# A change to a kernel

A Trainium2 kernel in raw Bass. Each change is traced through the code before it is run; then its result is given, and at the end why.

## The inputs

The reference program's inputs, by name, type and shape:

~~~text
x: float32 [12500, 64]
src: int32 [400000]
dst: int32 [400000]
edge_attr_64: float32 [400000, 64]
edge_weight1: float32 [400000, 1]
L0_gnn_Wl: float32 [64, 64]
L0_gnn_bl: float32 [64]
L0_gnn_Wn: float32 [64, 64]
L0_gnn_bn: float32 [64]
L1_gnn_W1: float32 [64, 64]
L1_gnn_as1: float32 [4, 16]
L1_gnn_ad1: float32 [4, 16]
L1_gnn_ae1: float32 [4, 16]
L1_gnn_We1: float32 [64, 1]
L1_gnn_b1: float32 [64]
L1_gnn_W2: float32 [64, 64]
L1_gnn_as2: float32 [4, 16]
L1_gnn_ad2: float32 [4, 16]
L1_gnn_ae2: float32 [4, 16]
L1_gnn_We2: float32 [64, 1]
L1_gnn_b2: float32 [64]
L1_gnn_gamma: float32 [64]
L1_gnn_beta: float32 [64]
~~~

## The kernel

This version passes the check below. Parts that the changes do not touch are left out, as marked.

~~~python
import concourse.bass as bass
from concourse import mybir
from contextlib import ExitStack
P = 128
N = 12500
E = 400000
D = 64
H, C = 4, 16
CHUNK = E // P
G = 25
GROUPS = CHUNK // G
# ... lines 12 to 17 stand in the diff
ROW = ACC + H
PROJ = ROW + H
PARTS = 5
JC = NJ // PARTS
NB = 4
HALF = PAIRS // 2
LO = 128
HI = -(-N // LO)
# ... lines 26 to 31 left out
I32 = mybir.dt.int32
# ... lines 33 to 41 left out
class Memory:
    def __init__(self, nc, ctx, ins):
        def sb(name, shape, dt=F32):
            return ctx.enter_context(nc.sbuf_tensor(name, shape, dt))
        def dram(name, shape, dt=F32):
            return nc.dram_tensor(name, shape, dt).ap()
# ... lines 48 to 53 stand in the diff
        self.edge_w = dram("edge_w_ordered", (E,))
        self.edge_attr = dram("edge_attr_ordered", (D, CHUNK, P))
        self.relu_table = dram("relu_table", (N, D))
        self.edge_sums = dram("edge_sums", (E, D))
        self.att_table = dram("att_table", (N, ROW))
        self.adst_table = dram("adst_table", (N, H))
        self.adst_edges = dram("adst_edges", (E, H))
        self.edge_rows = dram("edge_rows", (E, ROW))
        self.counts = dram("counts", (HI * LO + 1, 1))
        self.ident = sb("ident", [P, P])
        self.ones = sb("ones", [P, P])
        self.head_mask = sb("head_mask", [D, H])
        self.before = sb("before", [P, P])
        self.unordered = sb("unordered", [1, 1], I32)
        self.w_edge = sb("w_edge", [D + 1, D])
        self.w_node = sb("w_node", [D, D])
        self.w_att = [sb(f"w_att{i}", [D, D]) for i in range(2)]
        self.heads = [sb(f"heads{i}", [D, 4]) for i in range(2)]
        self.place = [sb(f"place{i}", [D, PROJ]) for i in range(2)]
        self.w_ext = [sb(f"w_ext{i}", [D, PROJ]) for i in range(2)]
        self.we_prod = [sb(f"we_prod{i}", [D, P]) for i in range(2)]
        self.c_edge = [sb(f"c_edge{i}", [P, H]) for i in range(2)]
        self.rows = sb("rows", [NP, 5, D])
        self.w_mean = sb("w_mean", [P, 1])
        self.keep = sb("keep", [P, CHUNK])
        self.ends = sb("ends", [P, 2], I32)
        self.cont = sb("cont", [ACC, P])
        self.through = sb("through", [ACC, P])
        self.chunk_end = sb("chunk_end", [P, 1])
        self.fix_from = sb("fix_from", [P, 1], U32)
        self.fix_to = sb("fix_to", [P, 1], U32)
        self.first_dst = sb("first_dst", [P, 1], U32)
        self.last_row = sb("last_row", [NP, NJ], U32)
        self.start_row = sb("start_row", [NP, NJ], U32)
        self.dst_hi = sb("dst_hi", [P, CHUNK], BF16)
        self.dst_lo = sb("dst_lo", [P, CHUNK], BF16)
        self.one_hot = sb("one_hot", [P, 2, G, HI + LO], BF16)
        self.stat = sb("stat", [P, 4, NJ])
        self.cols = sb("cols", [P, 8, D])
        self.chunk_tmp = sb("chunk_tmp", [P, 6, P])
        self.x_nodes = sb("x_nodes", [NP, NJ, D])
        self.h_nodes = sb("h_nodes", [NP, NJ, D])
        self.aside = sb("aside", [NP, NJ, H])
        self.aself = sb("aself", [NP, NJ, H])
# ... lines 98 to 103 stand in the diff
        for s in shape:
            size *= s
        v = (self.work if of is None else of)[0:parts, at:at + size]
        if dt is not F32:
            v = v.bitcast(dt)
        names = "abcd"[:len(shape)]
        if len(shape) > 1:
# ... lines 111 to 138 stand in the diff
    dve.drain()
# ... lines 140 to 148 left out
    dve.wait_ge(std_ready, nth)
# ... lines 150 to 153 left out
def standard_deviation(nc, act, stat, cols, std_wanted, std_ready, nth):
    act.wait_ge(std_wanted, nth)
    nc.scalar.activation(stat[0:NP, 2, cols], stat[0:NP, 2, cols], ACT.Sqrt).then_inc(std_ready, 1)
def setup(nc, m, ctx):
    ins = m.ins
    def sem(name):
        return ctx.enter_context(nc.semaphore(name))
    weights_in = sem("weights_in")
    x_in = [sem(f"x_in{c}") for c in range(PARTS)]
    mean_ready = sem("mean_ready")
    centred = sem("centred")
# ... lines 165 to 175 left out
    sq = m.area(0, NJ, D, parts=NP, of=m.stream)
    dst_all = m.area(0, CHUNK, dt=I32)
    falls = m.area(CHUNK, CHUNK)
    seam = m.area(2 * CHUNK, 2, dt=I32)
    fall = m.cols[:, 0, 0:1]
    ps_falls = m.psum[:, 0:1]
    with nc.Block() as blk:
        @blk.sync
        def _(sp):
# ... lines 185 to 190 left out
            for to, what in ((m.src, ins["src"]), (m.dst, ins["dst"]), (m.edge_w, ins["edge_weight1"].rearrange("e o -> (e o)"))):
# ... lines 192 to 199 left out
        def _(pe):
# ... lines 201 to 203 left out
        def _(pool):
# ... lines 205 to 210 left out
        def _(act):
# ... lines 212 to 240 left out
        def _(dve):
# ... lines 242 to 267 left out
                nc.vector.scalar_tensor_tensor(h, h, 0.0, along(rstd[:, part(c)], 2, D), ALU.max, ALU.mult).then_inc(table_ready, 1)
            dve.wait_ge(falls_summed, 1)
            nc.vector.tensor_copy(m.unordered[:, :], ps_falls[0:1, :])
            dve.drain()
def order_edges(nc, m):
    ins = m.ins
    names = ["loaded", "cursor_cleared", "tile_ready", "spread", "cursor_in", "cursor_ready", "cursor_out", "counts_in",
             "totals_ready", "before_ready", "bases_ready", "bases_out", "base_in", "attr_in", "flipped", "record_ready",
             "record_out", "record_in", "unflipped", "attr_ready", "attr_out", "record_used", "stored"]
    sems = {n: nc.alloc_semaphore(name=f"order_{n}") for n in names}
    (loaded, cursor_cleared, tile_ready, spread, cursor_in, cursor_ready, cursor_out, counts_in, totals_ready,
     before_ready, bases_ready, bases_out, base_in, attr_in, flipped, record_ready, record_out, record_in, unflipped,
     attr_ready, attr_out, record_used, stored) = (sems[n] for n in names)
    dst, src = (m.area(k * CHUNK, CHUNK, dt=I32) for k in range(2))
    weight, rank = (m.area(k * CHUNK, CHUNK) for k in (2, 3))
    at = 4 * CHUNK
    lanes, same, later = (m.area(at + k * P, P) for k in range(3))
    at += 3 * P
    record = m.area(at, ROW)
    at += ROW
    index, place = (m.area(at + k, 1, dt=U32) for k in range(2))
    dst_col, cursor, total, after, new = (m.area(at + 2 + k, 1) for k in range(5))
    at += 8
    counts, bases, node_ones = (m.area(at + k * NJ, NJ, parts=NP) for k in range(3))
    at += 3 * NJ
    attr = m.area(at, P, parts=D)
    at += P
    zeros = m.area(at, NJ, parts=NP)
# ... lines 296 to 299 left out
    cursors = m.counts[0:N, :]
    cursors_v = cursors.rearrange("(p j) o -> p (j o)", p=NP)
    records = m.edge_rows.rearrange("(p f) c -> p f c", p=P)
    inputs = ((dst, ins["dst"]), (src, ins["src"]), (weight, ins["edge_weight1"].rearrange("e o -> (e o)")))
    outputs = ((m.dst, dst), (m.src, src), (m.edge_w, weight))
    with nc.Block() as blk:
        @blk.sync
        def _(sp):
# ... lines 308 to 310 left out
            sp.dma_start(cursors_v, zeros).then_inc(cursor_cleared, 16)
# ... lines 312 to 315 left out
            sp.dma_start(attr, ins["edge_attr"][:, 0, :]).then_inc(attr_in, 16)
            with sp.Fori(1, CHUNK) as f:
                sp.wait_ge(flipped, f)
                sp.sem_inc(m.turn, 1)
                sp.dma_start(attr, ins["edge_attr"][:, bass.ds(f, 1), :].rearrange("k f p -> k (f p)")).then_inc(attr_in, 16)
            sp.wait_ge(record_out, 16 * CHUNK)
            with sp.Fori(0, CHUNK) as f:
                sp.dma_start(record, records[:, bass.ds(f, 1), :].rearrange("p f c -> p (f c)")).then_inc(record_in, 16)
                sp.wait_ge(attr_ready, f + 1)
                sp.sem_inc(m.turn, 1)
                sp.dma_start(m.edge_attr[:, bass.ds(f, 1), :].rearrange("k f p -> k (f p)"), attr).then_inc(attr_out, 16)
                sp.wait_ge(attr_out, 16 * (f + 1))
                sp.wait_ge(record_used, f + 1)
                sp.sem_inc(m.turn, 1)
            for to, what in outputs:
                sp.dma_start(to.rearrange("(p f) -> p f", p=P), what).then_inc(stored, 16)
            sp.wait_ge(stored, 48)
        @blk.gpsimd
        def _(pool):
            rows = bass.IndirectOffsetOnAxis(index, 0)
            pool.wait_ge(cursor_cleared, 16)
            with pool.Fori(0, CHUNK) as f:
                pool.wait_ge(tile_ready, f + 1)
                pool.sem_inc(m.turn, 1)
                pool.indirect_dma_start(cursor, None, cursors, rows).then_inc(cursor_in, 16)
                pool.wait_ge(cursor_ready, f + 1)
                pool.sem_inc(m.turn, 1)
                pool.indirect_dma_start(cursors, bass.IndirectOffsetOnAxis(place, 0), new, None,
                                        bounds_check=N - 1, oob_is_err=False).then_inc(cursor_out, 16)
                pool.wait_ge(cursor_out, 16 * (f + 1))
                pool.sem_inc(m.turn, 1)
            pool.wait_ge(bases_out, 16)
            with pool.Fori(0, CHUNK) as f:
                pool.wait_ge(tile_ready, f + CHUNK + 1)
                pool.sem_inc(m.turn, 1)
                pool.indirect_dma_start(cursor, None, cursors, rows).then_inc(base_in, 16)
                pool.wait_ge(record_ready, f + 1)
                pool.sem_inc(m.turn, 1)
                pool.indirect_dma_start(m.edge_rows, bass.IndirectOffsetOnAxis(place, 0), record, None).then_inc(record_out, 16)
        @blk.tensor
        def _(pe):
# ... lines 357 to 361 left out
            with pe.Fori(0, CHUNK) as f:
                pe.wait_ge(tile_ready, f + CHUNK + 1)
                pe.wait_ge(attr_in, 16 * (f + 1))
                pe.sem_inc(m.turn, 1)
                nc.tensor.transpose(ps_rows, attr, m.ident[0:D, 0:D]).then_inc(flipped, 1)
            with pe.Fori(0, CHUNK) as f:
                pe.wait_ge(record_in, 16 * (f + 1))
                pe.sem_inc(m.turn, 1)
                nc.tensor.transpose(ps_attr, record[:, 0:D], m.ident[:, :]).then_inc(unflipped, 1)
        @blk.vector
        def _(dve):
# ... lines 373 to 377 left out
            with dve.Fori(0, CHUNK) as f:
# ... lines 379 to 401 left out
                dve.sem_inc(m.turn, 1)
# ... lines 403 to 412 left out
            with dve.Fori(0, CHUNK) as f:
# ... lines 414 to 417 left out
                nc.vector.tensor_copy(record[:, D + 1:D + 2], src[:, bass.ds(f, 1)])
                nc.vector.tensor_copy(record[:, D + 2:D + 3], weight[:, bass.ds(f, 1)])
                nc.vector.tensor_copy(new, rank[:, bass.ds(f, 1)])
# ... lines 421 to 428 left out
                dve.sem_inc(m.turn, 1)
            with dve.Fori(0, CHUNK) as f:
                dve.wait_ge(record_in, 16 * (f + 1))
                nc.vector.tensor_copy(dst[:, bass.ds(f, 1)], record[:, D:D + 1])
                nc.vector.tensor_copy(src[:, bass.ds(f, 1)], record[:, D + 1:D + 2])
                nc.vector.tensor_copy(weight[:, bass.ds(f, 1)], record[:, D + 2:D + 3])
# ... lines 435 to 437 left out
        def _(act):
            with act.Fori(0, CHUNK) as f:
                act.wait_ge(unflipped, f + 1)
                act.sem_inc(m.turn, 1)
                nc.scalar.copy(attr, ps_attr).then_inc(attr_ready, 1)
    nc.clear_and_free_semaphores([sems[n] for n in names])
    nc.all_engine_barrier()
def message_edges(nc, m, ctx, unordered):
    ins = m.ins
    def sem(name):
# ... lines 448 to 453 stand in the diff
    terms_free = sem("terms_free")
    rows_ready = sem("rows_ready")
    stored = [sem(f"stored{k}") for k in range(2)]
# ... lines 457 to 472 left out
    ranges_in = sem("ranges_in")
# ... lines 474 to 483 stand in the diff
    dst_all = m.area(at, CHUNK, dt=I32)
# ... lines 485 to 500 stand in the diff
    wsum = m.cols[:, 2, 0:1]
    fix = m.cols[:, 1, 0:4]
    ends_b = m.chunk_tmp[:, 0:2, 0:ACC]
    last = m.chunk_tmp[0:ACC, 2, :]
# ... lines 505 to 511 left out
    with nc.Block() as blk:
        @blk.sync
# ... lines 514 to 540 stand in the diff
            with sp.If(unordered < 1):
                stream(ins["edge_attr"])
            with sp.If(unordered > 0):
                stream(m.edge_attr)
            sp.wait_ge(adst_cleared, 16)
# ... lines 546 to 559 stand in the diff
                                        bass.IndirectOffsetOnAxis(m.first_dst[:, :], 0)).then_inc(fix_in, 16)
            with pool.Fori(0, QUADS) as i:
# ... lines 562 to 568 stand in the diff
            nc.tensor.matmul(ps_ends[:, 0, :], ends_b[:, 0, :], m.ident[:, :], start=True, stop=True)
# ... lines 570 to 573 left out
            nc.tensor.matmul(ps_w, m.ones[:, :], wsum, start=True, stop=True).then_inc(products_ready, 1)
# ... lines 575 to 593 stand in the diff
                pe.wait_ge(hot, nth)
                for t in range(G):
# ... lines 596 to 613 stand in the diff
                for half, (lo, hi) in enumerate(SPLIT):
                    act.wait_ge(projected, READY + 2 * g + half + 1)
# ... lines 616 to 627 stand in the diff
                act.dma_start(m.counts[0:1, :], zeros[0:1, 0:1]).then_inc(counts_out, 16)
                act.wait_ge(counts_out, 32)
                act.dma_start(count, m.counts[1:N + 1, :].rearrange("(p j) o -> p (j o)", p=NP)).then_inc(ranges_in, 16)
                act.dma_start(start, m.counts[0:N, :].rearrange("(p j) o -> p (j o)", p=NP)).then_inc(ranges_in, 16)
            act.wait_ge(zeros_ready, 1)
# ... lines 633 to 640 stand in the diff
                nc.vector.memset(attr[k][D:D + 1], 1.0)
            nc.vector.memset(zeros, 0.0)
            nc.vector.memset(m.one_hot[:, :, 0:2, :], 0.0)
            nc.vector.memset(keeps[:, :, 0:1], 0.0)
            dve.drain()
# ... lines 646 to 651 stand in the diff
            dve.drain()
            dve.sem_inc(keep_ready, 1)
            for k, f in enumerate((0, CHUNK - 1)):
# ... lines 655 to 671 left out
            nc.vector.tensor_copy(lanes, m.chunk_tmp[:, 5, :].bitcast(I32))
            nc.vector.tensor_single_scalar(ew_all.bitcast(I32), dst_all, LO.bit_length() - 1, ALU.logical_shift_right)
            dve.drain()
            nc.vector.tensor_copy(m.dst_hi[:, :], ew_all.bitcast(I32))
            dve.drain()
            nc.vector.tensor_single_scalar(ew_all.bitcast(I32), dst_all, LO - 1, ALU.bitwise_and)
            dve.drain()
            nc.vector.tensor_copy(m.dst_lo[:, :], ew_all.bitcast(I32))
# ... lines 680 to 684 left out
            nc.vector.tensor_copy(last, ps_ends[:, 1, :])
# ... lines 686 to 688 left out
            nc.vector.tensor_tensor(m.cont[:, 1:P], ps_ends[:, 0, 1:P], last[:, 0:P - 1], ALU.is_equal)
            nc.vector.tensor_tensor(m.through[:, :], ps_ends[:, 0, :], last, ALU.is_equal)
# ... lines 691 to 694 left out
            nc.vector.tensor_copy(terms[:, :, 0:1], sums[1][:, :, G:W])
# ... lines 696 to 702 stand in the diff
                dve.drain()
                nc.vector.tensor_copy(terms[:, :, 0:1], sums[k][:, :, G:W]).then_inc(terms_free, 1)
            def make_hot(slot, group, nth):
                dve.wait_ge(counted, nth)
                nc.vector.tensor_tensor(hi_hot[:, slot], along(m.dst_hi[:, bass.ds(group * G, G)], 2, HI),
# ... lines 708 to 719 stand in the diff
                nc.vector.tensor_scalar(run_count, run_count, ps_before, None, ALU.add).then_inc(counts_ready, 1)
# ... lines 721 to 732 left out
            run_halves(dve, first, between, scan)
# ... lines 734 to 742 left out
class Projection:
    def __init__(self, nc, m, sem):
        at = 2 * NJ * ROW
        self.nc, self.m = nc, m
        self.flipped = [m.area(at + k * NB * NP, NB, NP, parts=D) for k in range(2)]
# ... lines 748 to 757 left out
    def tensor(self, pe, rows, weight, cols):
        before = self.parts["pe"] * (JC // NB)
        self.parts["pe"] += 1
        product = self.product(cols)
        def flip(b):
            for q in range(NB):
                last = self.nc.tensor.transpose(self.flipped_ps[b % 2][:, q, :], rows[:, b * NB + q, :], self.m.ident[0:NP, 0:NP])
            last.then_inc(self.flipped_ready, 1)
        def multiply(b):
            pe.wait_ge(self.flipped_out, before + b + 1)
            for q in range(NB):
                j = b * NB + q
                last = self.nc.tensor.matmul(product[:, j // 5, j % 5, :], self.flipped[b % 2][:, q, :], weight,
# ... lines 771 to 781 left out
        before = self.parts["act"] * (JC // NB)
# ... lines 783 to 786 left out
    def wait_product(self, eng, who):
        self.parts[who] += 1
        eng.wait_ge(self.product_ready, self.parts[who])
class AttentionTable:
    def __init__(self, nc, m, sem, layer, projection):
        self.nc, self.m, self.layer, self.projection = nc, m, layer, projection
        self.table = m.area(NJ * ROW, NJ, ROW, parts=NP)
# ... lines 794 to 798 left out
        self.first = m.cols[:, 7, 0:H]
    def vector(self, dve, c):
# ... lines 801 to 803 left out
        table, aside, aself = self.table[:, part(c), :], m.aside[:, part(c), :], m.aself[:, part(c), :]
        nc.vector.tensor_copy(table.rearrange("p (a j) c -> p a j c", j=5), product[:, :, :, 0:ROW])
        nc.vector.tensor_copy(aside.rearrange("p (a j) c -> p a j c", j=5), product[:, :, :, ROW:PROJ]).then_inc(self.projection.product_taken, 1)
# ... lines 807 to 817 left out
    def gpsimd(self, pool):
        m = self.m
        for j in range(NJ):
            if j % JC == 0:
                pool.wait_ge(self.part_ready, j // JC + 1)
            pool.indirect_dma_start(m.adst_edges, bass.IndirectOffsetOnAxis(m.start_row[:, j:j + 1], 0),
                                    m.aside[:, j, :], None, bounds_check=E - 1, oob_is_err=False).then_inc(self.starts_out, 16)
        pool.wait_ge(self.out, 16 * (PARTS + 1))
        pool.indirect_dma_start(self.first, None, m.adst_table,
                                bass.IndirectOffsetOnAxis(m.first_dst[:, :], 0)).then_inc(self.first_in, 16)
    def sync(self, sp):
        m = self.m
        for c in range(PARTS):
            sp.wait_ge(self.part_ready, c + 1)
            sp.dma_start(m.att_table.rearrange("(p j) c -> p j c", p=NP)[:, part(c), :], self.table[:, part(c), :]).then_inc(self.out, 16)
# ... lines 833 to 835 left out
        sp.dma_start(m.adst_edges.rearrange("(p f) h -> p f h", p=P)[:, 0, :], self.first).then_inc(self.first_out, 16)
        sp.wait_ge(self.out, 16 * (PARTS + 1))
        sp.wait_ge(self.first_out, 16)
def message_nodes(nc, m, ctx):
    def sem(name):
        return ctx.enter_context(nc.semaphore(f"nodes_{name}"))
# ... lines 842 to 850 left out
    std_ready = sem("std_ready")
# ... lines 852 to 858 stand in the diff
    fix = m.cols[:, 0, :]
    ps_tail = m.psum[0:D, 3072:3072 + P]
    ps_carry = m.psum[:, 3584:3584 + D]
    with nc.Block() as blk:
        @blk.gpsimd
        def _(pool):
            pool.indirect_dma_start(fix, None, m.edge_sums,
                                    bass.IndirectOffsetOnAxis(m.fix_from[:, :], 0)).then_inc(fix_in, 16)
            pool.wait_ge(fix_ready, 1)
            pool.indirect_dma_start(m.edge_sums, bass.IndirectOffsetOnAxis(m.fix_to[:, :], 0), fix, None,
# ... lines 869 to 871 left out
            for j in range(NJ):
                pool.indirect_dma_start(agg[:, j, :], None, m.edge_sums, bass.IndirectOffsetOnAxis(m.last_row[:, j:j + 1], 0),
                                        bounds_check=E - 1, oob_is_err=False).then_inc(m.node_in[j // JC], 16)
            table.gpsimd(pool)
        @blk.tensor
        def _(pe):
# ... lines 878 to 885 left out
        def _(act):
# ... lines 887 to 891 left out
        def _(sp):
            table.sync(sp)
        @blk.vector
        def _(dve):
            nc.vector.tensor_copy(tail[:, 0:D], last_sums[:, :, G]).then_inc(tail_ready, 1)
# ... lines 897 to 909 left out
            nc.vector.tensor_tensor(m.x_nodes[:, :, :], m.x_nodes[:, :, :], along(m.rows[:, 0, :], 1, NJ), ALU.add)
            dve.drain()
            for c in range(PARTS):
# ... lines 913 to 922 left out
                table.vector(dve, c)
def attention_edges(nc, m, ctx, layer):
    ins = m.ins
    def sem(name):
# ... lines 927 to 932 stand in the diff
    scores_ready = sem("scores_ready")
# ... lines 934 to 936 left out
    stored = [sem(f"stored{k}") for k in range(2)]
    W = G + 1
    at = 0
    def take(*shape):
        nonlocal at
        v = m.area(at, *shape)
        for s in shape[1:]:
            shape = (shape[0] * s,)
        at += shape[0]
# ... lines 946 to 952 stand in the diff
    weight_in = [take(G) for _ in range(2)]
    adst_s = take(H, W)
    adst = [take(H, W) for _ in range(2)]
    keep = take(H, W)
    reset = take(H, W)
    score = take(H, W)
    raw = take(H, G)
    edge_term = take(H, G)
    args = take(2, H, W)
# ... lines 962 to 967 stand in the diff
    def by_head(v):
        return v.rearrange("p (h c) g -> p h c g", h=H)
    with nc.Block() as blk:
        @blk.sync
        def _(sp):
            def load_idx(q, g):
                sp.dma_start(m.idx[:, q, :], src_v[:, bass.ds(g * G, G)]).then_inc(m.idx_in[q], 16)
# ... lines 975 to 1009 stand in the diff
            def lay_out(k, g, n):
                keep_g = along(m.keep[:, bass.ds(g * G, G)], 1, H)
                nc.scalar.activation(keep[:, :, 1:W], keep_g, ACT.Copy)
# ... lines 1013 to 1026 stand in the diff
                act.wait_ge(rows_ready, g + 1)
# ... lines 1028 to 1040 stand in the diff
            nc.vector.memset(reset[:, :, 0:1], NEG)
            nc.vector.memset(args[:, 0, :, 0:1], NEG)
            nc.vector.memset(adst[1][:, :, G:W], 0.0)
            nc.vector.memset(maxima[1][:, :, G:W], NEG)
# ... lines 1045 to 1056 stand in the diff
                nc.vector.tensor_tensor(edge_term, along(weight_in[k], 1, H), along(m.c_edge[layer][:, :], 2, G), ALU.mult)
                dve.drain()
                dve.wait_ge(laid_out, g + 1)
                nc.vector.tensor_tensor_scan(flat(adst[k]), flat(keep), flat(adst_s), 0.0, ALU.mult, ALU.add)
# ... lines 1061 to 1068 stand in the diff
                nc.vector.tensor_tensor_scan(flat(maxima[k]), flat(reset), flat(score), 0.0, ALU.add, ALU.max)
                dve.drain()
                nc.vector.tensor_tensor(args[:, 0, :, 1:W], maxima[k][:, :, 0:G], reset[:, :, 1:W], ALU.add)
                nc.vector.tensor_tensor(args[:, 1, :, 1:W], score[:, :, 1:W], maxima[k][:, :, 1:W], ALU.subtract)
                dve.drain()
# ... lines 1074 to 1085 stand in the diff
        return ctx.enter_context(nc.semaphore(f"nodes{layer}_{name}"))
    fix_in = sem("fix_in")
# ... lines 1088 to 1106 left out
    table = None if final else AttentionTable(nc, m, sem, layer + 1, projection)
    W = G + 1
    last_sums = m.area(0, ACC, W)
    last_max = m.area(2 * ACC * W, H, W)
    rows_n = m.area(0, NJ, ROW, parts=NP)
    rows_s = m.area(NJ * ROW, NJ, ROW, parts=NP)
    sq = m.area(NJ * ROW, NJ, D, parts=NP)
    feats = m.area(0, NJ, D, parts=NP, of=m.stream)
# ... lines 1115 to 1123 left out
    with nc.Block() as blk:
        @blk.gpsimd
        def _(pool):
            pool.indirect_dma_start(fix, None, m.edge_rows,
                                    bass.IndirectOffsetOnAxis(m.fix_from[:, :], 0)).then_inc(fix_in, 16)
# ... lines 1129 to 1139 left out
        def _(pe):
# ... lines 1141 to 1146 left out
            def add_up(k, source, ready):
                for c in range(PARTS):
                    pe.wait_ge(ready, c + 1)
                    for q in range(JC // NB):
                        j = c * JC + q * NB
                        last = nc.tensor.matmul(ps_sum[k], m.ones[0:NP, 0:NP], source[:, j:j + NB, :].rearrange("p j c -> p (j c)"),
                                                start=(j == 0), stop=(j == NJ - NB))
                last.then_inc(sums_spread, 1)
# ... lines 1155 to 1160 left out
        def _(act):
# ... lines 1162 to 1178 left out
        def _(sp):
            sp.wait_ge(tail_ready, 1)
            sp.dma_start(rows_s, m.att_table.rearrange("(p j) c -> p j c", p=NP)).then_inc(self_in, 16)
# ... lines 1182 to 1189 left out
        def _(dve):
# ... lines 1191 to 1225 left out
            nc.vector.memset(rows_n[:, :, ACC:ROW], NEG).then_inc(cleared, 1)
# ... lines 1227 to 1244 left out
            for c in range(PARTS):
                J = part(c)
                dve.wait_ge(m.node_in[c], 16 * JC * (layer + 2))
# ... lines 1248 to 1265 left out
                nc.vector.tensor_tensor(feats[:, J, :], feats[:, J, :], along(m.rows[:, 1 + layer, :], 1, JC), ALU.add).then_inc(feats_ready, 1)
# ... lines 1267 to 1278 left out
            nc.vector.tensor_scalar(scale, scale, 1.0 / N, BN_EPS, ALU.mult, ALU.add).then_inc(std_wanted, 1)
# ... lines 1280 to 1284 left out
            for c in range(PARTS):
# ... lines 1286 to 1294 left out
                else:
                    nc.vector.tensor_tensor(f, f, along(m.rows[:, 4, :], 1, JC), ALU.add).then_inc(projection.rows_ready, 1)
# ... lines 1297 to 1300 left out
def build(nc, ins, out):
    ctx = ExitStack()
    with ctx:
        m = Memory(nc, ctx, ins)
        setup(nc, m, ctx)
        unordered = nc.values_load(m.unordered[0:1, 0:1], min_val=0, max_val=2 * P,
                                   skip_runtime_bounds_check_because="it is a sum of 2 * P zeros and ones")
# ... lines 1308 to 1311 left out
        for layer in range(2):
# ... lines 1313 to 1337 left out
~~~

## The check

Each version is built for the chip and then run in the instruction-level simulator with its race detector on. The run must end, and the outputs must be finite and agree with the reference within bounds. A version can fail by a data race, a semaphore race, a deadlock, NaN or inf, wrong values, a read of memory that it has not written, or a refusal by the build. The simulator fills memory that was never written with NaN and refuses most reads of bytes that still belong to an earlier tile.

## Change 1, to the kernel above

~~~diff
--- before.py
+++ after.py
@@ -12,6 +12,10 @@
 PAIRS = GROUPS // 2
 QUADS = GROUPS // 4
 AHEAD = 4
+FEW = G - 1
+ROWS = P // 2
+LOADS = 32
+QHALF = QUADS // 2
 NP, NJ = 125, 100
 HC = C + 1
 ACC = H * HC
@@ -48,6 +52,7 @@
         self.ins = ins
         self.node_in = [ctx.enter_context(nc.semaphore(f"node_in{c}")) for c in range(PARTS)]
         self.idx_in = [ctx.enter_context(nc.semaphore(f"idx_in{q}")) for q in range(AHEAD)]
+        self.row_idx_in = [ctx.enter_context(nc.semaphore(f"row_idx_in{a}")) for a in range(2)]
         self.turn = ctx.enter_context(nc.semaphore("turn"))
         self.src = dram("src_ordered", (E,), I32)
         self.dst = dram("dst_ordered", (E,), I32)
@@ -98,6 +103,7 @@
         self.work = sb("work", [P, 16000])
         self.stream = sb("stream", [P, 2 * G * P])
         self.idx = sb("idx", [P, AHEAD, G], U32)
+        self.row_idx = sb("row_idx", [1, 2, P], I32)
         self.psum = ctx.enter_context(nc.psum_tensor("psum", [P, 4096], F32))
     def area(self, at, *shape, parts=P, dt=F32, of=None):
         size = 1
@@ -111,28 +117,35 @@
             v = v.rearrange("p (" + " ".join(names) + ") -> p " + " ".join(names),
                             **{n: s for n, s in zip(names, shape)})
         return v
-def run(eng, body):
-    with eng.Fori(0, PAIRS) as i:
-        for k in range(2):
-            body(k, 2 * i + k, i)
-    body(0, 2 * PAIRS, PAIRS)
 def idx_loads(q, passes):
     return 16 * passes * (QUADS + (q == 0))
 def run_quads(eng, body):
     with eng.Fori(0, QUADS) as i:
         for q in range(AHEAD):
             body(q, 4 * i + q, i)
-    body(0, 4 * QUADS, QUADS)
-def run_halves(eng, first, between, second, close=None):
-    for start, end, body in ((0, HALF, first), (HALF, PAIRS, second)):
+    body(0, 4 * QUADS, QUADS, last=True)
+def run_halves(eng, first, between, second):
+    for start, end, body in ((0, QHALF, first), (QHALF, QUADS, second)):
         with eng.Fori(start, end) as i:
-            for k in range(2):
-                body(k, 2 * i + k, i)
-            if close is not None:
-                close(i)
+            for q in range(AHEAD):
+                body(q, 4 * i + q, i)
         if start == 0:
             between()
-    second(0, 2 * PAIRS, PAIRS)
+    second(0, 4 * QUADS, QUADS, last=True)
+def alone(q):
+    return q % 2 == 0
+def tiles_of(q, last):
+    return G if last or not alone(q) else FEW
+def tiles_before(q, i, last):
+    k = q % 2
+    return (2 * i + q // 2) * (FEW if k == 0 else G) + tiles_of(q, last)
+def fetch_rows(nc, m, sp, rows, table, a, lo, done):
+    for start in range(lo, lo + ROWS, LOADS):
+        _, nodes = nc.values_load_multi_w_load_instructions(
+            m.row_idx[0:1, a, start:start + LOADS], engines=[mybir.EngineType.SP], min_val=0, max_val=N - 1,
+            skip_runtime_bounds_check_because="they are numbers of nodes")
+        for e, node in enumerate(nodes):
+            sp.dma_start(rows[start + e:start + e + 1, FEW, :], table[bass.ds(node, 1), :]).then_inc(done, 16)
 def layer_norm(nc, dve, x, y, sq, stat, cols, std_wanted, std_ready, nth):
     total, mean, var, rstd = (stat[0:NP, i, cols] for i in range(4))
     nc.vector.tensor_reduce(total, x, AX.X, ALU.add)
@@ -448,6 +461,7 @@
         return ctx.enter_context(nc.semaphore(f"l0_{name}"))
     attr_in = [sem(f"attr_in{k}") for k in range(2)]
     gathered = [sem(f"gathered{k}") for k in range(2)]
+    rows_in = [sem(f"rows_in{a}") for a in range(2)]
     projected = sem("projected")
     relued = sem("relued")
     scanned = sem("scanned")
@@ -474,10 +488,8 @@
     fix_in = sem("fix_in")
     W = G + 1
     attr = [m.area(k * G * P, G, P, parts=D + 1, of=m.stream) for k in range(2)]
-    rows_g = [m.area(k * G * D, G, D) for k in range(2)]
-    at = 2 * G * D
-    zeros = m.area(at, 500)
-    at += G * D
+    rows_g = [m.area(q * G * D, G, D) for q in range(AHEAD)]
+    at = AHEAD * G * D
     keeps = m.area(at, D, W)
     at += D * W
     sums = [m.area(at + k * D * W, D, W) for k in range(2)]
@@ -485,16 +497,19 @@
     ew_all = m.area(at + CHUNK, CHUNK)
     at += 2 * D * W
     rows_out = [m.area(at + k * G * D, G, D) for k in range(2)]
+    at += 2 * G * D
+    zeros = m.area(at, 500)
     SPLIT = ((0, 13), (13, G))
     proj = m.psum[:, 0:13 * D]
     terms = m.psum[:, 1024:1024 + D * W].rearrange("p (c g) -> p c g", c=D)
     BANK = 8
-    READY = 4
+    READY = 8
     lanes = m.psum[:, 3072:3072 + LO]
     ps_count = m.psum[0:HI, 3584:3584 + LO]
     ps_before = m.psum[0:HI, 3584 + LO:3584 + LO + 1]
     src_v = m.src.bitcast(U32).rearrange("(p f) -> p f", p=P)
     dst_v = m.dst.rearrange("(p f) -> p f", p=P)
+    row_v = m.src.rearrange("(p f) -> f p", p=P)
     out_v = m.edge_sums.rearrange("(p f) c -> p f c", p=P)
     hi_hot, lo_hot = m.one_hot[:, :, :, 0:HI], m.one_hot[:, :, :, HI:HI + LO]
     ends_f = m.cols[:, 0, 0:2]
@@ -514,27 +529,48 @@
         def _(sp):
             def load_idx(q, g):
                 sp.dma_start(m.idx[:, q, :], src_v[:, bass.ds(g * G, G)]).then_inc(m.idx_in[q], 16)
+            def load_row_idx(a, g):
+                sp.dma_start(m.row_idx[:, a, :], row_v[bass.ds(g * G + FEW, 1), :]).then_inc(m.row_idx_in[a], 16)
             for q in range(AHEAD):
                 load_idx(q, q)
+            for a in range(2):
+                load_row_idx(a, 2 * a)
             sp.dma_start(dst_all, dst_v).then_inc(dst_in, 16)
             sp.dma_start(ew_all, m.edge_w.rearrange("(p f) -> p f", p=P)).then_inc(ew_in, 16)
             def stream(edge_attr):
                 def load_attr(k, g):
                     sp.dma_start(attr[k][0:D], edge_attr[:, bass.ds(g * G, G), :]).then_inc(attr_in[k], 16)
                 def more_idx(q, i):
-                    sp.wait_ge(gathered[q % 2], 16 * G * (2 * i + q // 2 + 1))
+                    sp.wait_ge(gathered[q % 2], 16 * tiles_before(q, i, False))
                     sp.sem_inc(m.turn, 1)
                     load_idx(q, 4 * i + q + AHEAD)
                 def more_attr(q, i):
                     sp.wait_ge(projected, READY + 2 * (4 * i + q + 1))
                     sp.sem_inc(m.turn, 1)
                     load_attr(q % 2, 4 * i + q + 2)
+                def more_rows(q, i):
+                    a = q // 2
+                    if alone(q):
+                        sp.wait_ge(m.row_idx_in[a], 16 * (i + 1))
+                        sp.sem_inc(m.turn, 1)
+                    fetch_rows(nc, m, sp, rows_g[2 * a], m.relu_table, a, 0 if alone(q) else ROWS, rows_in[a])
                 for k in range(2):
                     load_attr(k, k)
-                with sp.Fori(0, QUADS - 1) as i:
+                for q in range(AHEAD):
+                    more_rows(q, 0)
+                for a in range(2):
+                    load_row_idx(a, 4 + 2 * a)
+                with sp.Fori(0, QUADS - 2) as i:
                     for q in range(AHEAD):
                         more_idx(q, i)
                         more_attr(q, i)
+                        more_rows(q, i + 1)
+                        if not alone(q):
+                            load_row_idx(q // 2, 4 * i + q + 7)
+                for q in range(AHEAD):
+                    more_idx(q, QUADS - 2)
+                    more_attr(q, QUADS - 2)
+                    more_rows(q, QUADS - 1)
                 more_idx(0, QUADS - 1)
                 for q in range(3):
                     more_attr(q, QUADS - 1)
@@ -546,14 +582,13 @@
         @blk.gpsimd
         def _(pool):
             nc.gpsimd.iota(m.chunk_tmp[:, 5, :].bitcast(I32), pattern=[[1, LO]], base=0, channel_multiplier=0).then_inc(lanes_ready, 1)
-            def body(q, g, i):
-                k = q % 2
+            def body(q, g, i, last=False):
                 pool.wait_ge(m.idx_in[q], 16 * (i + 1))
-                pool.wait_ge(projected, READY + 2 * (4 * i + q) - 2)
+                pool.wait_ge(projected, 2 * (4 * i + q) + 2)
                 pool.sem_inc(m.turn, 1)
-                for t in range(G):
-                    pool.indirect_dma_start(rows_g[k][:, t, :], None, m.relu_table,
-                                            bass.IndirectOffsetOnAxis(m.idx[:, q, t:t + 1], 0)).then_inc(gathered[k], 16)
+                for t in range(tiles_of(q, last)):
+                    pool.indirect_dma_start(rows_g[q][:, t, :], None, m.relu_table,
+                                            bass.IndirectOffsetOnAxis(m.idx[:, q, t:t + 1], 0)).then_inc(gathered[q % 2], 16)
             def between():
                 pool.wait_ge(counts_out, 32)
                 pool.indirect_dma_start(fix[:, 0:1], None, m.counts,
@@ -562,7 +597,7 @@
                 for q in range(AHEAD):
                     body(q, 4 * i + q, i)
             between()
-            body(0, 4 * QUADS, QUADS)
+            body(0, 4 * QUADS, QUADS, last=True)
         @blk.tensor
         def _(pe):
             pe.wait_ge(parts_ready, 1)
@@ -575,19 +610,22 @@
             for slot in range(2):
                 zero = m.one_hot[:, slot, 0, :]
                 nc.tensor.matmul(ps_count, zero[:, 0:HI], zero[:, HI:HI + LO], start=(slot == 0), stop=False).then_inc(counted, 1)
-            def project(k, g, n):
-                pe.wait_ge(attr_in[k], 16 * (n + 1))
+            def project(q, g, i, last=False):
+                k = q % 2
+                pe.wait_ge(attr_in[k], 16 * (2 * i + q // 2 + 1))
                 for half, (lo, hi) in enumerate(SPLIT):
                     pe.wait_ge(relued, 2 * g + half + 1)
                     for t in range(lo, hi):
                         nc.tensor.matmul(proj[:, (t - lo) * D:(t - lo + 1) * D], attr[k][:, t, :], m.w_edge[:, :],
                                          start=(t - lo) % BANK == 0, stop=False)
                     if half == 0:
-                        pe.wait_ge(gathered[k], 16 * G * (n + 1))
+                        pe.wait_ge(gathered[k], 16 * tiles_before(q, i, last))
+                        if alone(q) and not last:
+                            pe.wait_ge(rows_in[q // 2], 16 * P * (i + 1))
                     for t in range(lo, hi, BANK):
                         end = min(t + BANK, hi)
                         last_one = nc.tensor.matmul(proj[:, (t - lo) * D:(end - lo) * D], m.ident[:, :],
-                                                    rows_g[k][:, t:end, :].rearrange("p g c -> p (g c)"),
+                                                    rows_g[q][:, t:end, :].rearrange("p g c -> p (g c)"),
                                                     start=False, stop=True)
                     last_one.then_inc(projected, 1)
             def count_up(slot, nth, close=False):
@@ -596,18 +634,20 @@
                     done = nc.tensor.matmul(ps_count, hi_hot[:, slot, t, :], lo_hot[:, slot, t, :],
                                             start=False, stop=close and t == G - 1)
                 done.then_inc(counts_closed if close else counted, 1)
-            def first(k, g, n):
-                project(k, g, n)
+            def first(q, g, i):
+                project(q, g, i)
                 for slot in range(2):
                     count_up(slot, 2 * g + slot + 1)
             def between():
-                count_up(0, GROUPS, close=True)
+                for nth in range(8 * QHALF + 1, GROUPS + 1):
+                    count_up((nth - 1) % 2, nth, close=nth == GROUPS)
                 pe.wait_ge(totals_ready, 1)
                 nc.tensor.matmul(ps_before, m.before[0:HI, 0:HI], run_count[:, LO - 1:LO], start=True, stop=True).then_inc(before_ready, 1)
             run_halves(pe, first, between, project)
         @blk.scalar
         def _(act):
-            def body(k, g, n):
+            def body(q, g, i, last=False):
+                k = q % 2
                 act.wait_ge(scanned, g + 1)
                 nc.scalar.activation(keeps[:, :, 1:W], along(m.keep[:, bass.ds(g * G, G)], 1, D), ACT.Copy)
                 act.wait_ge(terms_free, g + 1)
@@ -616,12 +656,10 @@
                     nc.scalar.activation(terms[:, :, 1 + lo:1 + hi],
                                          proj[:, 0:(hi - lo) * D].rearrange("p (g c) -> p c g", c=D), ACT.Relu).then_inc(relued, 1)
                 act.wait_ge(scanned, g + 2)
+                act.wait_ge(stored[k], 16 * (2 * i + q // 2 + 1))
                 nc.scalar.activation(rows_out[k], sums[k][:, :, 1:W].rearrange("p c g -> p g c"), ACT.Copy).then_inc(rows_ready, 1)
                 act.wait_ge(rows_ready, g + 1)
                 act.dma_start(out_v[:, bass.ds(g * G, G), :], rows_out[k]).then_inc(stored[k], 16)
-            def close(i):
-                for k in range(2):
-                    act.wait_ge(stored[k], 16 * (i + 1))
             def between():
                 act.wait_ge(counts_ready, 1)
                 act.dma_start(m.counts[1:HI * LO + 1, :].rearrange("(p j) o -> p (j o)", p=HI), run_count).then_inc(counts_out, 16)
@@ -633,8 +671,9 @@
             act.dma_start(m.adst_edges.rearrange("(p k f) h -> p k (f h)", p=P, k=25),
                           along(zeros, 1, 25)).then_inc(adst_cleared, 16)
             act.wait_ge(keep_ready, 1)
-            run_halves(act, body, between, body, close)
-            act.wait_ge(stored[0], 16 * (PAIRS + 1))
+            run_halves(act, body, between, body)
+            act.wait_ge(stored[0], 16 * (PAIRS + 2))
+            act.wait_ge(stored[1], 16 * (PAIRS + 1))
         @blk.vector
         def _(dve):
             for k in range(2):
@@ -646,6 +685,8 @@
             dve.sem_inc(zeros_ready, 1)
             dve.sem_inc(projected, READY)
             dve.sem_inc(relued, 1)
+            for k in range(2):
+                dve.sem_inc(stored[k], 16)
             dve.wait_ge(dst_in, 16)
             nc.vector.memset(m.keep[:, 0:1], 0.0)
             nc.vector.tensor_tensor(m.keep[:, 1:CHUNK], dst_all[:, 1:CHUNK], dst_all[:, 0:CHUNK - 1], ALU.is_equal)
@@ -696,7 +737,8 @@
             dve.drain()
             dve.sem_inc(scanned, 1)
             dve.sem_inc(terms_free, 1)
-            def scan(k, g, n):
+            def scan(q, g, i, last=False):
+                k = q % 2
                 dve.wait_ge(relued, 2 * g + 3)
                 nc.vector.tensor_tensor_scan(sums[k].rearrange("p c g -> p (c g)"), keeps.rearrange("p c g -> p (c g)"),
                                              terms.rearrange("p c g -> p (c g)"), 0.0, ALU.mult, ALU.add).then_inc(scanned, 1)
@@ -708,12 +750,13 @@
                                         along(lanes[:, 0:HI], 1, G), ALU.is_equal)
                 nc.vector.tensor_tensor(lo_hot[:, slot], along(m.dst_lo[:, bass.ds(group * G, G)], 2, LO),
                                         along(lanes, 1, G), ALU.is_equal).then_inc(hot, 1)
-            def first(k, g, n):
+            def first(q, g, i):
                 for slot in range(2):
                     make_hot(slot, 2 * g + slot, 2 * g + slot + 1)
-                scan(k, g, n)
+                scan(q, g, i)
             def between():
-                make_hot(0, GROUPS - 1, GROUPS)
+                for nth in range(8 * QHALF + 1, GROUPS + 1):
+                    make_hot((nth - 1) % 2, nth - 1, nth)
                 dve.wait_ge(counts_closed, 1)
                 nc.vector.tensor_tensor_scan(run_count, row_ones, ps_count, 0.0, ALU.mult, ALU.add).then_inc(totals_ready, 1)
                 dve.wait_ge(before_ready, 1)
@@ -852,7 +895,7 @@
     projection = Projection(nc, m, sem)
     table = AttentionTable(nc, m, sem, 0, projection)
     W = G + 1
-    last_sums = m.area(3 * G * D + D * W, D, W)
+    last_sums = m.area(AHEAD * G * D + D * W, D, W)
     agg = m.area(0, NJ, D, parts=NP)
     sq = m.area(0, NJ, D, parts=NP, of=m.stream)
     tail, tail_t, run_t, carry_t = (m.chunk_tmp[:, i, :] for i in range(4))
@@ -927,6 +970,7 @@
         return ctx.enter_context(nc.semaphore(f"edges{layer}_{name}"))
     inputs_in = [sem(f"inputs_in{k}") for k in range(2)]
     gathered = [sem(f"gathered{k}") for k in range(2)]
+    rows_in = [sem(f"rows_in{a}") for a in range(2)]
     used = [sem(f"used{k}") for k in range(2)]
     carries_ready = sem("carries_ready")
     laid_out = sem("laid_out")
@@ -946,7 +990,7 @@
         return v
     sums = [take(ACC, W) for _ in range(2)]
     maxima = [take(H, W) for _ in range(2)]
-    rows_g = [take(G, ROW) for _ in range(2)]
+    rows_g = [take(G, ROW)] + [m.area(q * G * ROW, G, ROW, of=m.stream) for q in range(AHEAD - 1)]
     rows_out = [take(G, ROW) for _ in range(2)]
     factors = take(ACC, W)
     adst_in = [take(G, H) for _ in range(2)]
@@ -962,6 +1006,7 @@
     terms = m.psum[:, 0:ACC * W].rearrange("p (c g) -> p c g", c=ACC)
     weights = m.psum[:, 2048:2048 + H * W].rearrange("p (h g) -> p h g", h=H)
     src_v = m.src.bitcast(U32).rearrange("(p f) -> p f", p=P)
+    row_v = m.src.rearrange("(p f) -> f p", p=P)
     w_v = m.edge_w.rearrange("(p f) -> p f", p=P)
     adst_v = m.adst_edges.rearrange("(p f) h -> p f h", p=P)
     out_v = m.edge_rows.rearrange("(p f) c -> p f c", p=P)
@@ -975,35 +1020,55 @@
             def load_inputs(k, g):
                 sp.dma_start(adst_in[k], adst_v[:, bass.ds(g * G, G), :]).then_inc(inputs_in[k], 16)
                 sp.dma_start(weight_in[k], w_v[:, bass.ds(g * G, G)]).then_inc(inputs_in[k], 16)
+            def load_row_idx(a, g):
+                sp.dma_start(m.row_idx[:, a, :], row_v[bass.ds(g * G + FEW, 1), :]).then_inc(m.row_idx_in[a], 16)
             def more_idx(q, i):
-                sp.wait_ge(gathered[q % 2], 16 * G * (2 * i + q // 2 + 1))
+                sp.wait_ge(gathered[q % 2], 16 * tiles_before(q, i, False))
                 sp.sem_inc(m.turn, 1)
                 load_idx(q, 4 * i + q + AHEAD)
             def more_inputs(q, i):
-                sp.wait_ge(used[q % 2], 2 * i + q // 2 + 2)
+                sp.wait_ge(used[q % 2], 2 * i + q // 2 + 3)
                 sp.sem_inc(m.turn, 1)
                 load_inputs(q % 2, 4 * i + q + 2)
+            def more_rows(q, i):
+                a = q // 2
+                if alone(q):
+                    sp.wait_ge(m.row_idx_in[a], 16 * (i + 1 + (layer + 1) * QUADS))
+                    sp.sem_inc(m.turn, 1)
+                fetch_rows(nc, m, sp, rows_g[2 * a], m.att_table, a, 0 if alone(q) else ROWS, rows_in[a])
             for q in range(AHEAD):
                 load_idx(q, q)
             for k in range(2):
                 load_inputs(k, k)
-            with sp.Fori(0, QUADS - 1) as i:
+            for a in range(2):
+                load_row_idx(a, 2 * a)
+            for q in range(AHEAD):
+                more_rows(q, 0)
+            for a in range(2):
+                load_row_idx(a, 4 + 2 * a)
+            with sp.Fori(0, QUADS - 2) as i:
                 for q in range(AHEAD):
                     more_idx(q, i)
                     more_inputs(q, i)
+                    more_rows(q, i + 1)
+                    if not alone(q):
+                        load_row_idx(q // 2, 4 * i + q + 7)
+            for q in range(AHEAD):
+                more_idx(q, QUADS - 2)
+                more_inputs(q, QUADS - 2)
+                more_rows(q, QUADS - 1)
             more_idx(0, QUADS - 1)
             for q in range(3):
                 more_inputs(q, QUADS - 1)
         @blk.gpsimd
         def _(pool):
-            def body(q, g, i):
-                k = q % 2
+            def body(q, g, i, last=False):
                 pool.wait_ge(m.idx_in[q], 16 * (i + 1) + idx_loads(q, layer + 1))
-                pool.wait_ge(used[k], 2 * i + q // 2 + 1)
+                pool.wait_ge(used[q % 2], 2 * i + q // 2 + 1)
                 pool.sem_inc(m.turn, 1)
-                for t in range(G):
-                    pool.indirect_dma_start(rows_g[k][:, t, :], None, m.att_table,
-                                            bass.IndirectOffsetOnAxis(m.idx[:, q, t:t + 1], 0)).then_inc(gathered[k], 16)
+                for t in range(tiles_of(q, last)):
+                    pool.indirect_dma_start(rows_g[q][:, t, :], None, m.att_table,
+                                            bass.IndirectOffsetOnAxis(m.idx[:, q, t:t + 1], 0)).then_inc(gathered[q % 2], 16)
             run_quads(pool, body)
         @blk.scalar
         def _(act):
@@ -1013,14 +1078,16 @@
                 nc.scalar.activation(reset[:, :, 1:W], keep_g, ACT.Copy, bias=NEG, scale=-NEG)
                 act.wait_ge(inputs_in[k], 32 * (n + 1))
                 nc.scalar.activation(adst_s[:, :, 1:W], adst_in[k].rearrange("p g h -> p h g"), ACT.Copy).then_inc(laid_out, 1)
-            def body(k, g, n, more=True):
+            def body(q, g, i, last=False):
+                k, n = q % 2, 2 * i + q // 2
                 act.wait_ge(scores_ready, g + 1)
                 act.wait_ge(scanned, g + 1)
                 nc.scalar.activation(weights[:, :, 1:W], args[:, 1, :, 1:W], ACT.Exp)
                 nc.scalar.activation(by_head(factors), along(args[:, 0, :, :], 2, HC), ACT.Exp).then_inc(exps_ready, 1)
-                if more:
+                if not last:
                     lay_out(1 - k, g + 1, n + k)
                 act.wait_ge(scanned, g + 2)
+                act.wait_ge(stored[k], 16 * (n + 1))
                 nc.scalar.activation(rows_out[k][:, :, ACC:ROW], maxima[k][:, :, 1:W].rearrange("p h g -> p g h"), ACT.Copy)
                 nc.scalar.activation(rows_out[k][:, :, 0:ACC], sums[k][:, :, 1:W].rearrange("p c g -> p g c"),
                                      ACT.Copy).then_inc(rows_ready, 1)
@@ -1028,13 +1095,9 @@
                 act.dma_start(out_v[:, bass.ds(g * G, G), :], rows_out[k]).then_inc(stored[k], 16)
             act.wait_ge(carries_ready, 1)
             lay_out(0, 0, 0)
-            with act.Fori(0, PAIRS) as i:
-                for k in range(2):
-                    body(k, 2 * i + k, i)
-                for k in range(2):
-                    act.wait_ge(stored[k], 16 * (i + 1))
-            body(0, 2 * PAIRS, PAIRS, more=False)
-            act.wait_ge(stored[0], 16 * (PAIRS + 1))
+            run_quads(act, body)
+            act.wait_ge(stored[0], 16 * (PAIRS + 2))
+            act.wait_ge(stored[1], 16 * (PAIRS + 1))
         @blk.vector
         def _(dve):
             nc.vector.memset(keep[:, :, 0:1], 0.0)
@@ -1045,12 +1108,14 @@
             nc.vector.memset(sums[1][:, :, G:W], 0.0)
             dve.drain()
             for k in range(2):
-                dve.sem_inc(used[k], 1)
+                dve.sem_inc(used[k], 2)
+                dve.sem_inc(stored[k], 16)
             dve.sem_inc(scanned, 1)
             dve.sem_inc(carries_ready, 1)
             def flat(v):
                 return v.rearrange("p a g -> p (a g)")
-            def body(k, g, n):
+            def body(q, g, i, last=False):
+                k, n = q % 2, 2 * i + q // 2
                 nc.vector.tensor_copy(adst_s[:, :, 0:1], adst[1 - k][:, :, G:W])
                 nc.vector.tensor_copy(score[:, :, 0:1], maxima[1 - k][:, :, G:W])
                 dve.wait_ge(inputs_in[k], 32 * (n + 1))
@@ -1061,8 +1126,10 @@
                 dve.drain()
                 nc.vector.tensor_tensor(edge_term, edge_term, adst[k][:, :, 1:W], ALU.add)
                 dve.drain()
-                dve.wait_ge(gathered[k], 16 * G * (n + 1))
-                nc.vector.tensor_tensor(raw, rows_g[k][:, :, ACC:ROW].rearrange("p g h -> p h g"), edge_term, ALU.add)
+                dve.wait_ge(gathered[k], 16 * tiles_before(q, i, last))
+                if alone(q) and not last:
+                    dve.wait_ge(rows_in[q // 2], 16 * P * (i + 1))
+                nc.vector.tensor_tensor(raw, rows_g[q][:, :, ACC:ROW].rearrange("p g h -> p h g"), edge_term, ALU.add)
                 dve.drain()
                 nc.vector.scalar_tensor_tensor(score[:, :, 1:W], raw, 0.2, raw, ALU.mult, ALU.max)
                 dve.drain()
@@ -1074,12 +1141,12 @@
                 nc.vector.tensor_tensor(args[:, 0, :, 1:W], args[:, 0, :, 1:W], maxima[k][:, :, 1:W], ALU.subtract).then_inc(scores_ready, 1)
                 nc.vector.tensor_copy(terms[:, :, 0:1], sums[1 - k][:, :, G:W])
                 dve.wait_ge(exps_ready, g + 1)
-                nc.vector.tensor_tensor(by_head(terms)[:, :, :, 1:W], by_head(rows_g[k][:, :, 0:ACC].rearrange("p g c -> p c g")),
+                nc.vector.tensor_tensor(by_head(terms)[:, :, :, 1:W], by_head(rows_g[q][:, :, 0:ACC].rearrange("p g c -> p c g")),
                                         along(weights[:, :, 1:W], 2, HC), ALU.mult).then_inc(used[k], 1)
                 dve.drain()
                 nc.vector.tensor_tensor_scan(flat(sums[k]), flat(factors), flat(terms), 0.0, ALU.mult, ALU.add).then_inc(scanned, 1)
                 dve.drain()
-            run(dve, body)
+            run_quads(dve, body)
 def attention_nodes(nc, m, ctx, layer, out):
     final = layer == 1
     def sem(name):
~~~

### Trace

1. Hunks in order.
- Constants FEW=24, ROWS=64, LOADS=32, QHALF=15.
- New semaphores `row_idx_in[2]` and new SBUF `row_idx [1,2,128]` I32.
- `run` goes. `run_halves` now steps by quads, and `tiles_of`, `tiles_before` and `fetch_rows` are added.
- message_edges: four `rows_g` slots, `zeros` moved, READY 8, `rows_in[2]`, and SP fetches tile 24 of even groups.
- The Pool gate is loosened, PE waits are recounted, the counting tail moves to `between`, and ACT waits `stored` per group.
- message_nodes: the `last_sums` offset.
- attention_edges: three `rows_g` slots in `m.stream`, `used` starts at 2, with the same fetch and recounted waits.

2. Space. In the work area, rows_g takes 0..6400, keeps to 8064, sums to 11392 and rows_out to 14592. `ew_all` is 11189..14314 and `zeros` 14592..15092, below 16000. `last_sums` = 6400+1664 = 8064 = sums[0], which group 124 (q=0) writes. In attention, the stream slots end at 3·1800 = 5400 of 6400. SBUF bytes per partition: small tensors and keep through start_row 20516, dst_hi/lo 12500, one_hot 22600, stat/cols/chunk_tmp 6720, nodes 51200, aside/aself 3200, work 64000, stream 25600, idx 400, row_idx 1024. The sum is 207760. The Trainium skill leaves about 208 KiB = 212992, so it fits, apart from allocations in unprinted lines.

3. Index rows. Each `row_idx[a]` gets group 2a, then 4+2a, then in trip i 4i+8 (q=1) or 4i+10 (q=3). At i=28 that is 120 and 122. Loads per pass are 1+1+29 = 31 = QUADS, so attention's offset `(layer + 1) * QUADS` agrees. Could a reload overtake the register reads? The half at q odd is loaded by SP before SP issues the reload, and the previous index DMA was waited for at q even. This closes.

4. Fetched rows. Does SP overwrite tile 24 while it is in use? `more_rows(q, i + 1)` follows `more_attr(q, i)`, which waits projected >= 8+2(4i+q+1), so group 4i+q is projected. For q=0 and 1 the target is slot 0, whose group 4i is done. For q=2 and 3 it is slot 2, whose group 4i+2 is done. In attention, used >= 2i+q//2+3 with an initial 2 means the same. PE waits `rows_in` 2048·(i+1), and the next 128 rows of that slot are issued only after consumption, so these increments never mix. The largest value is 63488.

5. Counting. The first half covers groups 0..59, hot sets 1..120. `between` does 121..125 on slots 0,1,0,1,0 on both PE and DVE, with close at 125 on PE. `counted` starts at 2, so waiting nth means nth-2 is used. No cycle: DVE scans group 59 before `between`.

6. Stored. DVE adds 16 to each before `keep_ready` (message) or `carries_ready` (attention). ACT waits 16(n+1) before rewriting rows_out[k], so one DMA is in flight per semaphore. Totals: stored[0] = 16·64 = 16(62+2) and stored[1] = 16·63. These match the final waits.

7. Tile counts. Even groups add 24 and odd ones 25. q=0, i=0 gives 24; q=2, i=0 gives 48; q=0, i=15 gives 31·24 = 744; the last gives 62·24+25 = 1513. These are the correct totals.

8. Pool gate in message_edges: `pool.wait_ge(projected, 2 * (4 * i + q) + 2)`. With READY 8, group g needs 2g+2, which is g-3 finished groups, the last being g-4. Slot g%4 is therefore free. For g=0..3 the needed values 2, 4, 6, 8 are all met by READY alone.

9. Which increments can meet PE's wait for group 0? PE waits gathered[0] >= 16·24 = 384. Pool may already issue group 2, which also increments `gathered[0]`, by up to another 384. Nothing makes Pool wait for group 0: the projected value 6 is in READY, and idx_in[2] was loaded up front. Before the change READY was 4, so group 2 needed projected 6, which only PE's finish of group 0 gives. Then no two groups of one parity were in flight.

10. Does queue order save this wait? The Trainium skill's DMA page says a semaphore counts up to 16 engines that finish independently. It says that with two DMAs in flight on one semaphore the wait can pass before the earlier one landed, because later early completions fill the count. One Pool queue does not order completion. So 384 can be made of 383 increments from group 0 and one from group 2, while part of tile 23 is missing.

11. A middle trip: i=15, q=0, g=60. PE waits 16·31·24−16·24+16·24 = 11904. Pool can issue g=62 once group 58 is projected. Its idx_in[2] load came after `more_idx(2, 14)`, which waits for gathered[0] through group 58 only. Group 60 is not covered. SP's own `more_idx` waits suffer in the same way: it may reload idx[0] while a group-60 gather is unfinished.

12. Attention repeats it. Pool waits used[k] >= n+1 with an initial 2, so groups n and n+1 of one parity both feed `gathered[k]`. DVE's `dve.wait_ge(gathered[k], 16 * tiles_before(...))` can be met by either.

13. PE's extra wait on `rows_in` concerns SP's row DMAs and says nothing about Pool's. By contrast `m.node_in[j // JC]` and `idx_in[q]` keep a semaphore for each set in flight, while `gathered` kept two for what became four slots.

14. Remaining doubt. Registers for 32 `values_load` results per call, called several times in a loop, might be refused by the build. The code shows no limit.

15. Weighing. Layout, counts, ring reuse and termination hold. The fault is the gathered wait that increments of group g+2 can help meet. It exists from the first groups of message_edges on any schedule the gates allow. The data race on rows_g follows from it, so the semaphore race is the expected first report.

Verdict before the run: it fails with a semaphore race (chance of passing: 17 in 100).

### Result

The version was refused by the build.

~~~text
ValueError: Your last dimension for src_ordered ap.ap=[[3125, 128]] isn't contiguous! This results in O(n) DMAs for 1 element each. Fix or silence with `dma_start(..., allow_slow_non_contiguous=True)` or `with nc.allow_non_contiguous_dma(reason=...)`, which add [1, 1] padding
  line 1377, in build: message_edges(nc, m, ctx, unordered)
  line 528, in message_edges: @blk.sync
  line 537, in _: load_row_idx(a, 2 * a)
  line 533, in load_row_idx: sp.dma_start(m.row_idx[:, a, :], row_v[bass.ds(g * G + FEW, 1), :]).then_inc(m.row_idx_in[a], 16)
~~~

## Trying a fix

The build stops at `load_row_idx(a, 2 * a)`, line 537. `row_v` views `src_ordered` as "f p", so its last dimension takes P = 128 single indices at step CHUNK = 3125; `attention_edges` prints the same load. The source needs a last dimension of step 1 unless the call or an enclosing context allows another. Elements FEW - 1 and FEW give runs of two, and `fetch_rows` takes the odd values; whole groups of 25 would cost 25600 bytes. Steps 9 to 12 also hold: groups g and g+2 share `gathered[g % 2]`, so each slot gets its own semaphore, counted per slot in `tiles_before`. The change already holds eight semaphores more than before, and this adds six; `attention_edges` therefore returns its semaphores after its block, as `order_edges` does.

~~~diff
--- before.py
+++ after.py
@@ -104,5 +104,5 @@
         self.stream = sb("stream", [P, 2 * G * P])
         self.idx = sb("idx", [P, AHEAD, G], U32)
-        self.row_idx = sb("row_idx", [1, 2, P], I32)
+        self.row_idx = sb("row_idx", [1, 2, 2 * P], I32)
         self.psum = ctx.enter_context(nc.psum_tensor("psum", [P, 4096], F32))
     def area(self, at, *shape, parts=P, dt=F32, of=None):
@@ -138,12 +138,11 @@
     return G if last or not alone(q) else FEW
 def tiles_before(q, i, last):
-    k = q % 2
-    return (2 * i + q // 2) * (FEW if k == 0 else G) + tiles_of(q, last)
+    return i * tiles_of(q, False) + tiles_of(q, last)
 def fetch_rows(nc, m, sp, rows, table, a, lo, done):
-    for start in range(lo, lo + ROWS, LOADS):
+    for start in range(lo, lo + ROWS, LOADS // 2):
         _, nodes = nc.values_load_multi_w_load_instructions(
-            m.row_idx[0:1, a, start:start + LOADS], engines=[mybir.EngineType.SP], min_val=0, max_val=N - 1,
+            m.row_idx[0:1, a, 2 * start:2 * start + LOADS], engines=[mybir.EngineType.SP], min_val=0, max_val=N - 1,
             skip_runtime_bounds_check_because="they are numbers of nodes")
-        for e, node in enumerate(nodes):
+        for e, node in enumerate(nodes[1::2]):
             sp.dma_start(rows[start + e:start + e + 1, FEW, :], table[bass.ds(node, 1), :]).then_inc(done, 16)
 def layer_norm(nc, dve, x, y, sq, stat, cols, std_wanted, std_ready, nth):
@@ -461,5 +460,5 @@
         return ctx.enter_context(nc.semaphore(f"l0_{name}"))
     attr_in = [sem(f"attr_in{k}") for k in range(2)]
-    gathered = [sem(f"gathered{k}") for k in range(2)]
+    gathered = [sem(f"gathered{q}") for q in range(AHEAD)]
     rows_in = [sem(f"rows_in{a}") for a in range(2)]
     projected = sem("projected")
@@ -510,5 +509,5 @@
     src_v = m.src.bitcast(U32).rearrange("(p f) -> p f", p=P)
     dst_v = m.dst.rearrange("(p f) -> p f", p=P)
-    row_v = m.src.rearrange("(p f) -> f p", p=P)
+    row_v = m.src.rearrange("(o p f) -> o p f", o=1, p=P)
     out_v = m.edge_sums.rearrange("(p f) c -> p f c", p=P)
     hi_hot, lo_hot = m.one_hot[:, :, :, 0:HI], m.one_hot[:, :, :, HI:HI + LO]
@@ -531,5 +530,6 @@
                 sp.dma_start(m.idx[:, q, :], src_v[:, bass.ds(g * G, G)]).then_inc(m.idx_in[q], 16)
             def load_row_idx(a, g):
-                sp.dma_start(m.row_idx[:, a, :], row_v[bass.ds(g * G + FEW, 1), :]).then_inc(m.row_idx_in[a], 16)
+                sp.dma_start(m.row_idx[:, a, :].rearrange("o (p e) -> o p e", e=2),
+                             row_v[:, :, bass.ds(g * G + FEW - 1, 2)]).then_inc(m.row_idx_in[a], 16)
             for q in range(AHEAD):
                 load_idx(q, q)
@@ -542,5 +542,5 @@
                     sp.dma_start(attr[k][0:D], edge_attr[:, bass.ds(g * G, G), :]).then_inc(attr_in[k], 16)
                 def more_idx(q, i):
-                    sp.wait_ge(gathered[q % 2], 16 * tiles_before(q, i, False))
+                    sp.wait_ge(gathered[q], 16 * tiles_before(q, i, False))
                     sp.sem_inc(m.turn, 1)
                     load_idx(q, 4 * i + q + AHEAD)
@@ -589,5 +589,5 @@
                 for t in range(tiles_of(q, last)):
                     pool.indirect_dma_start(rows_g[q][:, t, :], None, m.relu_table,
-                                            bass.IndirectOffsetOnAxis(m.idx[:, q, t:t + 1], 0)).then_inc(gathered[q % 2], 16)
+                                            bass.IndirectOffsetOnAxis(m.idx[:, q, t:t + 1], 0)).then_inc(gathered[q], 16)
             def between():
                 pool.wait_ge(counts_out, 32)
@@ -620,5 +620,5 @@
                                          start=(t - lo) % BANK == 0, stop=False)
                     if half == 0:
-                        pe.wait_ge(gathered[k], 16 * tiles_before(q, i, last))
+                        pe.wait_ge(gathered[q], 16 * tiles_before(q, i, last))
                         if alone(q) and not last:
                             pe.wait_ge(rows_in[q // 2], 16 * P * (i + 1))
@@ -968,7 +968,9 @@
     ins = m.ins
     def sem(name):
-        return ctx.enter_context(nc.semaphore(f"edges{layer}_{name}"))
+        held.append(nc.alloc_semaphore(name=f"edges{layer}_{name}"))
+        return held[-1]
+    held = []
     inputs_in = [sem(f"inputs_in{k}") for k in range(2)]
-    gathered = [sem(f"gathered{k}") for k in range(2)]
+    gathered = [sem(f"gathered{q}") for q in range(AHEAD)]
     rows_in = [sem(f"rows_in{a}") for a in range(2)]
     used = [sem(f"used{k}") for k in range(2)]
@@ -1007,5 +1009,5 @@
     weights = m.psum[:, 2048:2048 + H * W].rearrange("p (h g) -> p h g", h=H)
     src_v = m.src.bitcast(U32).rearrange("(p f) -> p f", p=P)
-    row_v = m.src.rearrange("(p f) -> f p", p=P)
+    row_v = m.src.rearrange("(o p f) -> o p f", o=1, p=P)
     w_v = m.edge_w.rearrange("(p f) -> p f", p=P)
     adst_v = m.adst_edges.rearrange("(p f) h -> p f h", p=P)
@@ -1022,7 +1024,8 @@
                 sp.dma_start(weight_in[k], w_v[:, bass.ds(g * G, G)]).then_inc(inputs_in[k], 16)
             def load_row_idx(a, g):
-                sp.dma_start(m.row_idx[:, a, :], row_v[bass.ds(g * G + FEW, 1), :]).then_inc(m.row_idx_in[a], 16)
+                sp.dma_start(m.row_idx[:, a, :].rearrange("o (p e) -> o p e", e=2),
+                             row_v[:, :, bass.ds(g * G + FEW - 1, 2)]).then_inc(m.row_idx_in[a], 16)
             def more_idx(q, i):
-                sp.wait_ge(gathered[q % 2], 16 * tiles_before(q, i, False))
+                sp.wait_ge(gathered[q], 16 * tiles_before(q, i, False))
                 sp.sem_inc(m.turn, 1)
                 load_idx(q, 4 * i + q + AHEAD)
@@ -1069,5 +1072,5 @@
                 for t in range(tiles_of(q, last)):
                     pool.indirect_dma_start(rows_g[q][:, t, :], None, m.att_table,
-                                            bass.IndirectOffsetOnAxis(m.idx[:, q, t:t + 1], 0)).then_inc(gathered[q % 2], 16)
+                                            bass.IndirectOffsetOnAxis(m.idx[:, q, t:t + 1], 0)).then_inc(gathered[q], 16)
             run_quads(pool, body)
         @blk.scalar
@@ -1127,5 +1130,5 @@
                 nc.vector.tensor_tensor(edge_term, edge_term, adst[k][:, :, 1:W], ALU.add)
                 dve.drain()
-                dve.wait_ge(gathered[k], 16 * tiles_before(q, i, last))
+                dve.wait_ge(gathered[q], 16 * tiles_before(q, i, last))
                 if alone(q) and not last:
                     dve.wait_ge(rows_in[q // 2], 16 * P * (i + 1))
@@ -1148,4 +1151,6 @@
                 dve.drain()
             run_quads(dve, body)
+    nc.clear_and_free_semaphores(held)
+    nc.all_engine_barrier()
 def attention_nodes(nc, m, ctx, layer, out):
     final = layer == 1
~~~

Both index loads now end in a step-1 run of two. `row_idx` grows by 1024 bytes, to 208784 by the trace's count, below 212992. A slot's next gathers start only after its group is consumed, so `gathered[q]` never mixes two groups; slot 0 ends at 31 * 24 + 25 tiles. The open risks are a clear that the race detector finds too early, for example on the last `used` increment, and the reload of `row_idx` after its register reads. Chance of passing: 57 in 100.

The patched version passed the check.

The run bears out that runs of two elements pass the builder and that the paths the program executed run clean; it was not run on a chip. The patch cures the refusal, keeping 128 small runs and discarding half of the loaded values. The `gathered` hunks fit steps 9 to 12, but no run tested them alone. Freeing the semaphores in `attention_edges` adds a clear and a barrier per layer; nothing printed shows that it was needed.

## Why change 1 failed

In raw Bass, as here, the builder refuses a `dma_start` whose last dimension is not contiguous unless the call or an enclosing `nc.allow_non_contiguous_dma` allows it; that rule comes from the message. The Trainium skill's DMA page gives its ground: such a dimension lowers to one descriptor per element. Before the change no `row_v` existed, and the printed loads of the same tensor used `src_v`, `"(p f) -> p f"`, whose last dimension has step 1.

The trace in hindsight. The miss lies at step 3, whose counts and order hold. It followed `load_row_idx` through its group numbers, its 31 loads per pass and its reload order, but never formed the access pattern of the source and took the DMA as legal. Step 14 did look for a build refusal, but at the registers of `values_load_multi_w_load_instructions`, which the message does not mention; the patched version makes twice as many of those calls and was built.

The semaphore race of steps 9 to 12 follows from the printed waits, since `gathered[q % 2]` could be fed by groups g and g+2 together. No run showed it: the failing version was never built, and the patched version counts each slot apart in both edge passes. Step 15 is false where it expects this race as the first report, and the verdict repeats it; a build refusal precedes any run. The recounted numbers 207760, 384, 744, 11904, 1513 and 63488 hold.

To carry over. When a change adds a DMA through a rearranged DRAM view, write out step and count of its last dimension before tracing its semaphores. In raw Bass, a last dimension that is not contiguous, as with the step of 3125 here, is refused by this builder unless the call or an enclosing context allows it.
